# A change to a kernel

A Trainium2 kernel in Tile for eight cores. Each change is traced through the code before it is run; then its result is given, and at the end why.

## The inputs

From the reference program:

~~~python
kernel_name = 'mk_recurrent_d1_jaxref_r8_d90832'
~~~

The reference program's inputs, by name, type and shape, before any split over the cores:

~~~text
L0_attn_hidden_states: bfloat16 [8, 512, 128]
L0_attn_Wq: bfloat16 [128, 128]
L0_attn_bq: bfloat16 [128]
L0_attn_Wk: bfloat16 [128, 128]
L0_attn_bk: bfloat16 [128]
L0_attn_Wv: bfloat16 [128, 128]
L0_attn_bv: bfloat16 [128]
L0_attn_Wo: bfloat16 [384, 128]
L0_attn_bo: bfloat16 [128]
L0_attn_Wg: bfloat16 [128, 3]
L0_attn_bg: bfloat16 [3]
L0_attn_Wc: bfloat16 [512, 128]
L0_attn_bc: bfloat16 [128]
L0_attn_Ws: bfloat16 [128, 1]
L0_attn_bs: bfloat16 [1]
L0_ffn_Wq: bfloat16 [1024, 128]
L0_ffn_keys: bfloat16 [8, 32, 2, 64]
L0_ffn_W_down: bfloat16 [8192, 128]
L0_ffn_W_up: bfloat16 [8192, 128]
~~~

## The kernel

This version passes the check below.

~~~python
import numpy as np
import concourse.bass as bass
import concourse.tile as tile
from concourse import mybir
from concourse.kernels.custom_comms.mesh import tile_mesh_allgather_device
F = mybir.dt.float32
B = mybir.dt.bfloat16
H = mybir.dt.float16
A = mybir.AluOpType
AF = mybir.ActivationFunctionType
X = mybir.AxisListType.X
SCALE = float(1.0 / np.sqrt(8.0))
PAD = -60000.0
NE = 57
E0, A0, B0, V0, U0, NR = 32, 41, 57, 73, 89, 105
def input_shard_spec():
    return {"L0_attn_hidden_states": (("core_a", "core_b", "hbm"), None, None)}
def candidates():
    rows = [(2, 2), (2, 3), (2, 4), None, None, None, (4, 2), (3, 2), (3, 3)]
    rows += [(0, j) for j in range(16)]
    rows += [(i, 0) for i in range(1, 16)] + [None]
    rows += [(1, j) for j in range(1, 8)] + [None] * 3 + [(i, 1) for i in range(7, 1, -1)]
    assert len(rows) == NE
    return rows
def constants():
    idn = np.eye(128, dtype=np.float16)
    tri = (np.arange(128)[:, None] < np.arange(128)[None, :]).astype(np.float16)
    iota = np.broadcast_to(np.arange(64, dtype=np.float16), (128, 64))
    sel = np.zeros((256, NE), np.float16)
    for e, ij in enumerate(candidates()):
        if ij is not None:
            sel[ij[0] * 16 + ij[1], e] = 1.0
    sel = sel.reshape(2, 128, NE).transpose(1, 0, 2).reshape(128, 2 * NE)
    return np.concatenate([idn, tri, iota, sel], axis=1)
def window_mask():
    w = np.arange(4)[:, None]
    q = np.arange(128)[None, :]
    k = np.arange(80)[None, :]
    ind = (q // 32 == w).astype(np.float32)
    msk = np.where((k >= 16 * w) & (k < 16 * w + 32), 0.0, -1.0e30).astype(np.float32)
    return np.concatenate([ind, msk], axis=1)
def kernel(tc, ins, outs):
    nc = tc.nc
    out = outs[0]
    x = ins["L0_attn_hidden_states"]
    g = lambda n: ins["L0_attn_" + n]
    wdn, wup, wqf, keys = (ins["L0_ffn_" + n] for n in ("W_down", "W_up", "Wq", "keys"))
    ctab = constants()
    NCST = ctab.shape[1]
    cst = nc.inline_tensor(ctab, name="cst")
    wmk = nc.inline_tensor(window_mask(), name="wmk")
    mm = nc.tensor.matmul
    act = nc.scalar.activation
    vtt = nc.vector.tensor_tensor
    with tc.tile_pool(name="sb", bufs=1) as sb, tc.tile_pool(
        name="ps", bufs=8, space=bass.MemoryType.PSUM
    ) as psp:
        def T(name, shape, dt):
            return sb.tile(shape, dt, name=name)
        def bank(name, shape, dt=F):
            return psp.tile(shape, dt, name=name, tag="bank")
        nc.scalar.preload_act_table_set("natural_log_exp_and_others")
        xs = T("xs", [128, 4, 128], B)
        nc.sync.dma_start(
            out=xs[:].rearrange("p (a b) d -> p a (b d)", a=2),
            in_=x[0].rearrange("(a p b) d -> p a (b d)", a=2, b=2),
        )
        cs = T("cs", [128, NCST], H)
        nc.sync.dma_start(out=cs[:], in_=cst[:, :])
        keyn = T("keyn", [128, 2, 128], B)
        nc.sync.dma_start(
            out=keyn[:], in_=keys[:, :, :, :].rearrange("(a h) k p d -> (h k) a (p d)", a=2)
        )
        wqr = T("wqr", [128, 8, 128], B)
        wq_v = wqf[:, :].rearrange("(p h d) k -> p d h k", p=2, h=8)
        for p in range(2):
            nc.sync.dma_start(out=wqr[64 * p : 64 * p + 64], in_=wq_v[p])
        wa = T("wa", [128, 3, 128], B)
        for i, n in enumerate(("Wq", "Wk", "Wv")):
            nc.sync.dma_start(out=wa[:, i, :], in_=g(n)[:, :])
        wdr = T("wdr", [128, 2, 128], B)
        nc.sync.dma_start(out=wdr[:], in_=wdn[0:256, :].rearrange("(c r) d -> r c d", c=2))
        wur = T("wur", [128, 2, 128], B)
        nc.sync.dma_start(out=wur[:], in_=wup[0:256, :].rearrange("(c r) d -> r c d", c=2))
        wo = T("wo", [128, 3, 128], B)
        nc.sync.dma_start(out=wo[:], in_=g("Wo")[:, :].rearrange("(c d) k -> d c k", c=3))
        wc = T("wc", [128, 4, 128], B)
        nc.sync.dma_start(out=wc[:], in_=g("Wc")[:, :].rearrange("(c d) k -> d c k", c=4))
        wm = T("wm", [4, 208], F)
        nc.sync.dma_start(out=wm[:], in_=wmk[:, :])
        epsc = T("epsc", [128, 1], F)
        nc.vector.memset(epsc[:], 1e-5)
        ones = T("ones", [128, 128], H)
        nc.vector.memset(ones[:], 1.0)
        half = T("half", [128, 4], F)
        nc.vector.memset(half[:], -0.5)
        ws2 = T("ws2", [128, 2], B)
        nc.gpsimd.dma_start(out=ws2[:, 0:1], in_=g("Ws")[:, :])
        bcol = T("bcol", [128, 3], B)
        for i, n in enumerate(("bq", "bc", "bv")):
            nc.gpsimd.dma_start(out=bcol[:, i : i + 1], in_=g(n)[:].rearrange("(d o) -> d o", o=1))
        wg = T("wg", [128, 3], B)
        nc.gpsimd.dma_start(out=wg[:], in_=g("Wg")[:, :])
        brow = T("brow", [1, 132], B)
        nc.gpsimd.dma_start(out=brow[:, 128:131], in_=g("bg")[:].rearrange("(o d) -> o d", o=1))
        nc.gpsimd.dma_start(out=brow[:, 0:128], in_=g("bo")[:].rearrange("(o d) -> o d", o=1))
        idh, trih, ioh = cs[:, 0:128], cs[:, 128:256], cs[:, 256:320]
        selm = lambda c: cs[:, 320 + NE * c : 320 + NE * (c + 1)]
        st = T("st", [128, 4, 6], F)
        mv = T("mv", [128, 4, 2], F)
        lv = T("lv", [128, 4], F)
        rstd = T("rstd", [128, 4], F)
        xnh = T("xnh", [128, 4, 128], H)
        xth = T("xth", [128, 512], H)
        def ln_half(a):
            for c in (2 * a, 2 * a + 1):
                nc.vector.bn_stats(st[:, c, :], xs[:, c, :])
            for c in (2 * a, 2 * a + 1):
                nc.vector.bn_aggr(mv[:, c, :], st[:, c, :])
            s2 = slice(2 * a, 2 * a + 2)
            act(lv[:, s2], mv[:, s2, 1], AF.Ln, bias=epsc[:])
            act(rstd[:, s2], lv[:, s2], AF.Exp, scale=-0.5)
            for c in (2 * a, 2 * a + 1):
                nc.vector.tensor_scalar(
                    xnh[:, c, :], xs[:, c, :], mv[:, c, 0:1], rstd[:, c : c + 1], A.subtract, A.mult
                )
            xt_ps = bank(f"xt_ps{a}", [128, 2, 128])
            for b in range(2):
                mm(xt_ps[:, b, :], xnh[:, 2 * a + b, :], idh, start=True, stop=True)
            nc.scalar.copy(
                xth[:, 256 * a : 256 * a + 256].rearrange("d (p b) -> d b p", b=2), xt_ps[:]
            )
        def xtile(c):
            a, b = c // 2, c % 2
            return xth[:, 256 * a : 256 * a + 256].rearrange("d (p b) -> d b p", b=2)[:, b, :]
        ln_half(0)
        kt_ps = bank("kt_ps", [128, 256])
        for a in range(2):
            mm(kt_ps[:, 128 * a : 128 * a + 128], keyn[:, a, :], idh, start=True, stop=True)
        kt = T("kt", [128, 256], B)
        nc.scalar.copy(kt[:], kt_ps[:])
        mh = T("mh", [128, 32, 2, 8], H)
        for p in range(2):
            m_ps = bank(f"m_ps{p}", [128, 8, 32])
            for h in range(8):
                mm(
                    m_ps[:, h, :],
                    wqr[64 * p : 64 * p + 64, h, :],
                    kt[64 * p : 64 * p + 64, 32 * h : 32 * h + 32],
                    start=True,
                    stop=True,
                )
            nc.scalar.copy(mh[:, :, p, :].rearrange("q k h -> q h k"), m_ps[:])
        xab = []
        S_t = []
        for hf in range(2):
            xa = T(f"xa{hf}", [128, 32, 2, 2, 8], H)
            xb = T(f"xb{hf}", [128, 32, 2, 2, 8], H)
            xab.append((xa, xb))
            S = T(f"S{hf}", [128, NR, 16], H)
            S_t.append(S)
        def sims_half(hf):
            xa = xab[hf][0]
            for cc in range(2):
                c = 2 * hf + cc
                s_ps = bank(f"s_ps{c}", [128, 32, 2, 8])
                mm(
                    s_ps[:].rearrange("q k p h -> q (k p h)"),
                    xtile(c),
                    mh[:].rearrange("q k p h -> q (k p h)"),
                    start=True,
                    stop=True,
                )
                nc.scalar.copy(xa[:, :, :, cc, :], s_ps[:])
        sims_half(0)
        ln_half(1)
        sims_half(1)
        for S in S_t:
            for lo, n in ((35, 3), (72, 1), (80, 3)):
                nc.gpsimd.memset(S[:, lo : lo + n, :], PAD)
        def mirror(src, dst, n):
            v = src.rearrange("q (b n) l -> q b n l", n=n)
            w = dst.rearrange("q (b n) l -> q b n l", n=n)
            m = n // 2
            a0, a1 = v[:, :, 0:m, :], v[:, :, m:n, :][:, :, ::-1, :]
            vtt(w[:, :, 0:m, :], a0, a1, A.max)
            vtt(w[:, :, m:n, :][:, :, ::-1, :], a0, a1, A.min)
        def clean(src, dst, n):
            v = src.rearrange("q (b n) l -> q b n l", n=n)
            w = dst.rearrange("q (b n) l -> q b n l", n=n)
            m = n // 2
            vtt(w[:, :, 0:m, :], v[:, :, 0:m, :], v[:, :, m:n, :], A.max)
            vtt(w[:, :, m:n, :], v[:, :, 0:m, :], v[:, :, m:n, :], A.min)
        def sort_half(hf):
            cur, nxt = (t[:].rearrange("q k p c h -> q k (p c h)") for t in xab[hf])
            for n in (2, 4, 8, 16):
                mirror(cur, nxt, n)
                cur, nxt = nxt, cur
                k = n // 2
                while k > 1:
                    clean(cur, nxt, k)
                    cur, nxt = nxt, cur
                    k //= 2
            vtt(nxt[:, 0:16], cur[:, 0:16], cur[:, 16:32][:, ::-1, :], A.max)
            cur, nxt = nxt, cur
            for n in (16, 8, 4, 2):
                clean(cur[:, 0:16], nxt[:, 0:16], n)
                cur, nxt = nxt, cur
            return cur[:, 0:16]
        def cand_half(hf, srt, eng):
            S = S_t[hf]
            tt = eng.tensor_tensor
            sx, sy = srt[:, :, 0:16], srt[:, :, 16:32]
            def bc(ap, n):
                return ap.to_broadcast([128, n, 16])
            zy = lambda j, n=1: S[:, A0 + j : A0 + j + n]
            zx = lambda i, n=1: S[:, B0 - 1 + i : B0 - 1 + i + n]
            tt(S[:, A0 : A0 + 16], sy, bc(sy[:, 0:1], 16), A.subtract)
            tt(S[:, B0 : B0 + 15], sx[:, 1:16], bc(sx[:, 0:1], 15), A.subtract)
            tt(S[:, V0 : V0 + 7], zy(1, 7), bc(zx(1), 7), A.add)
            tt(S[:, V0 + 10 : V0 + 16], zx(2, 6)[:, ::-1], bc(zy(1), 6), A.add)
            tt(S[:, E0 : E0 + 3], zy(2, 3), bc(zx(2), 3), A.add)
            tt(S[:, E0 + 6 : E0 + 8], zx(3, 2)[:, ::-1], bc(zy(2), 2), A.add)
            tt(S[:, E0 + 8 : E0 + 9], zx(3), zy(3), A.add)
        def weights_half(hf):
            S = S_t[hf]
            ex = T(f"ex{hf}", [128, NE, 16], H)
            act(ex[:], S[:, E0 : E0 + NE], AF.Exp)
            W1 = T(f"W1{hf}", [128, 40, 16], H)
            W2 = T(f"W2{hf}", [128, 40, 16], H)
            K = T(f"K{hf}", [128, 48, 16], H)
            vtt(S[:, U0 : U0 + 16], S[:, A0 : A0 + 16], S[:, B0 : B0 + 16][:, ::-1], A.max)
            clean(S[:, V0 : V0 + 32], S[:, 0:32], 16)
            clean(S[:, 0:40], W1[:], 8)
            clean(W1[:], W2[:], 4)
            clean(W2[:], W1[:], 2)
            vtt(K[:, 0:16], W1[:, 0:16], W1[:, 16:32][:, ::-1], A.max)
            vtt(K[:, 16:24], K[:, 0:8], K[:, 8:16], A.min)
            clean(K[:, 16:24], K[:, 24:32], 8)
            clean(K[:, 24:32], K[:, 16:24], 4)
            clean(K[:, 16:24], K[:, 24:32], 2)
            nc.gpsimd.tensor_copy(K[:, 37:38], S[:, E0 + 8 : E0 + 9])
            vtt(K[:, 32:37], K[:, 26:31], W1[:, 32:37][:, ::-1], A.min)
            vtt(K[:, 38:42], K[:, 31:35], K[:, 34:38], A.max)
            vtt(K[:, 42:44], K[:, 38:40], K[:, 40:42], A.max)
            vtt(K[:, 44:45], K[:, 42:43], K[:, 43:44], A.max)
            mk = T(f"mk{hf}", [128, NE, 16], H)
            vtt(mk[:], S[:, E0 : E0 + NE], K[:, 44:45].to_broadcast([128, NE, 16]), A.is_ge)
            w = T(f"w{hf}", [128, NE, 16], H)
            vtt(w[:], ex[:], mk[:], A.mult)
            den = T(f"den{hf}", [128, 16], F)
            nc.vector.tensor_reduce(den[:], w[:].rearrange("q e l -> q l e"), axis=X, op=A.add)
            rd = T(f"rd{hf}", [128, 1, 16], H)
            with nc.allow_low_precision("softmax weights are held in fp16"):
                nc.vector.reciprocal(rd[:, 0, :], den[:])
            wn = T(f"wn{hf}", [128, NE, 2, 8], H)
            vtt(wn[:].rearrange("q e c h -> q e (c h)"), w[:], rd[:].to_broadcast([128, NE, 16]), A.mult)
            return wn
        idf = T("idf", [128, 128], F)
        nc.gpsimd.tensor_copy(idf[:], idh)
        nc.gpsimd.memset(ws2[:, 1:2], 1.0)
        wmb = T("wmb", [4, 208], B)
        nc.gpsimd.tensor_copy(wmb[:], wm[:])
        bcf = T("bcf", [128, 1], F)
        nc.gpsimd.tensor_copy(bcf[:], bcol[:, 1:2])
        srt0 = sort_half(0)
        cand_half(0, srt0, nc.gpsimd)
        wdu_ps = bank("wdu_ps", [128, 256])
        for c in range(2):
            mm(wdu_ps[:, 0:NE], wdr[:, c, :], selm(c), start=(c == 0), stop=(c == 1))
        for c in range(2):
            mm(wdu_ps[0:NE, 128:256], selm(c), wur[:, c, :], start=(c == 0), stop=(c == 1))
        wdt = T("wdt", [128, NE], B)
        nc.scalar.copy(wdt[:], wdu_ps[:, 0:NE])
        wu = T("wu", [NE, 128], B)
        nc.scalar.copy(wu[:], wdu_ps[0:NE, 128:256])
        ht_ps = bank("ht_ps", [NE, 512])
        mm(ht_ps[:], wdt[:], xth[:], start=True, stop=True)
        gt = T("gt", [NE, 512], F)
        act(gt[:], ht_ps[:], AF.Gelu)
        g_ps = bank("g_ps", [128, 4, 3])
        for c in range(4):
            mm(g_ps[:, c, :], ones[0:1, :], brow[:, 128:131], start=True, stop=False)
            mm(g_ps[:, c, :], xth[:, 128 * c : 128 * c + 128], wg[:], start=False, stop=True)
        gs = T("gs", [128, 4, 3], F)
        act(gs[:], g_ps[:], AF.Tanh, scale=0.5)
        sm = T("sm", [128, 10], F)
        nc.gpsimd.memset(sm[:], 1.0)
        nc.gpsimd.tensor_scalar(gs[:], gs[:], 0.5, 0.5, A.mult, A.add)
        gsum = T("gsum", [128, 4], F)
        nc.gpsimd.tensor_tensor(gsum[:], gs[:, :, 0], gs[:, :, 1], A.add)
        nc.gpsimd.tensor_tensor(gsum[:], gsum[:], gs[:, :, 2], A.add)
        nc.gpsimd.tensor_scalar(sm[:, 6:10], gsum[:], 1e-6, None, A.add)
        xr_ps = bank("xr_ps", [128, 4, 128])
        for c in range(4):
            mm(xr_ps[:, c, :], xs[:, c, :], idh, start=True, stop=True)
        xrt = T("xrt", [128, 4, 128], B)
        nc.scalar.copy(xrt[:], xr_ps[:])
        u_ps = bank("u_ps", [128, 8])
        for c in range(4):
            mm(u_ps[:, c : c + 1], xrt[:, c, :], ws2[:, 0:1], start=True, stop=True)
        mm(u_ps[:, 4:5], ones[:], ws2[:, 0:1], start=True, stop=True)
        ncol = T("ncol", [128, 6], F)
        nc.vector.tensor_copy(ncol[:, 4:5], u_ps[:, 4:5])
        nc.vector.scalar_tensor_tensor(
            ncol[:, 0:4], mv[:, :, 0], ncol[:, 4:5], u_ps[:, 0:4], A.mult, A.subtract
        )
        nc.gpsimd.tensor_tensor(ncol[:, 0:4], ncol[:, 0:4], rstd[:], A.mult)
        sc_ps = bank("sc_ps", [128, 512])
        for c in range(4):
            mm(
                sc_ps[:, 128 * c : 128 * c + 128],
                ncol[:, c : c + 1].to_broadcast([128, 128]),
                idf[:],
                start=True,
                stop=True,
            )
        lg = T("lg", [128, 4], F)
        junk = T("junk", [128, 512], H)
        for c in range(4):
            act(junk[:], sc_ps[:], AF.Sign, bias=ncol[:, c : c + 1], scale=-1.0, accum_out=lg[:, c : c + 1])
        mt = T("mt", [128, 2, 2], H)
        mtf = T("mtf", [128, 4], F)
        nc.vector.tensor_scalar(mt[:].rearrange("p a b -> p (a b)"), lg[:], -384.0, None, A.is_le)
        nc.vector.tensor_scalar(mtf[:], lg[:], -384.0, None, A.is_le)
        pos_ps = bank("pos_ps", [128, 2, 2])
        kw = dict(skip_group_check=True)
        mm(pos_ps[:], trih, mt[:, :, 0:1].to_broadcast([128, 2, 2]), start=True, stop=False, **kw)
        mm(pos_ps[:], trih, mt[:, :, 1:2].to_broadcast([128, 2, 2]), start=False, stop=False, **kw)
        for b in range(2):
            mm(pos_ps[:, 1, :], ones[:], mt[:, 0, b : b + 1].to_broadcast([128, 2]), start=False, stop=False, **kw)
        mm(pos_ps[:, :, 1], idh, mt[:, :, 0], start=False, stop=True, **kw)
        pos = T("pos", [128, 4], F)
        nc.vector.tensor_copy(pos[:], pos_ps[:].rearrange("p a b -> p (a b)"))
        sel = T("sel", [128, 4, 64], H)
        for c in range(4):
            nc.vector.tensor_scalar(
                sel[:, c, :], ioh, pos[:, c : c + 1], mtf[:, c : c + 1], A.is_equal, A.mult
            )
        wt_ps = bank("wt_ps", [128, 3, 128])
        for i in range(3):
            mm(wt_ps[:, i, :], wa[:, i, :], idh, start=True, stop=True)
        wt = T("wt", [128, 3, 128], B)
        nc.scalar.copy(wt[:], wt_ps[:])
        av_ps = bank("av_ps", [128, 512])
        wo_f = wo[:].rearrange("d c k -> d (c k)")
        mm(av_ps[:, 0:128], wt[:, 0, :], wt[:, 1, :], start=True, stop=True)
        mm(av_ps[:, 128:512], wt[:, 2, :], wo_f, start=True, stop=True)
        av = T("av", [128, 512], H)
        nc.scalar.copy(av[:], av_ps[:])
        qa = av[:, 0:128]
        vo_w = lambda i: av[:, 128 + 128 * i : 256 + 128 * i]
        cb_ps = bank("cb_ps", [128, 512])
        mm(cb_ps[:, 384:385], wt[:, 1, :], bcol[:, 0:1], start=True, stop=True)
        mm(cb_ps[0:1, 0:384], bcol[:, 2:3], wo_f, start=True, stop=True)
        cq = T("cq", [128, 1], F)
        nc.scalar.copy(cq[:], cb_ps[:, 384:385])
        bvo = T("bvo", [1, 384], H)
        nc.scalar.copy(bvo[:], cb_ps[0:1, 0:384])
        xc_ps = bank("xc_ps", [128, 512])
        for c in range(4):
            mm(xc_ps[:, 128:192], xnh[:, c, :], sel[:, c, :], start=(c == 0), stop=(c == 3))
        for r in range(4):
            mm(
                xc_ps[:, 0:128],
                wc[:, r, :],
                xth[:].rearrange("d (n r) -> d r n", r=4)[:, r, :],
                start=(r == 0),
                stop=(r == 3),
            )
        xc = T("xc", [128, 192], H)
        act(xc[:, 0:128], xc_ps[:, 0:128], AF.Identity, bias=bcf[:])
        nc.scalar.copy(xc[:, 128:192], xc_ps[:, 128:192])
        q_ps = bank("q_ps", [128, 512])
        mm(q_ps[:, 0:272], qa, xth[:, 0:272], start=True, stop=True)
        mm(q_ps[:, 272:464], qa, xc[:], start=True, stop=True)
        qw = T("qw", [128, 16, 32], H)
        act(qw[:, :, 0:16], q_ps[:, 0:256].rearrange("d (w i) -> d w i", i=16), AF.Identity, bias=cq[:])
        act(qw[:, :, 16:32], q_ps[:, 16:272].rearrange("d (w i) -> d w i", i=16), AF.Identity, bias=cq[:])
        qc = T("qc", [128, 192], H)
        act(qc[:], q_ps[:, 272:464], AF.Identity, bias=cq[:])
        vw_ps = bank("vw_ps", [80, 4, 128])
        for i in range(4):
            mm(vw_ps[:, i, :], ones[0:1, 0:80], bvo[:, 256:384], start=True, stop=False)
            mm(vw_ps[:, i, :], xth[:, 64 * i : 64 * i + 80], vo_w(2), start=False, stop=True)
        vw = T("vw", [80, 4, 128], H)
        nc.scalar.copy(vw[:], vw_ps[:])
        vc_ps = bank("vc_ps", [128, 2, 128])
        for i, (lo, n) in enumerate(((0, 128), (128, 64))):
            mm(vc_ps[0:n, i, :], ones[0:1, 0:n], bvo[:, 128 * i : 128 * i + 128], start=True, stop=False)
            mm(vc_ps[0:n, i, :], xc[:, lo : lo + n], vo_w(i), start=False, stop=True)
        vc = T("vc", [128, 2, 128], H)
        nc.scalar.copy(vc[:, 0, :], vc_ps[:, 0, :])
        nc.scalar.copy(vc[0:64, 1, :], vc_ps[0:64, 1, :])
        a_ps = bank("a_ps", [128, 512])
        for i in range(4):
            o = a_ps[:, 80 * i : 80 * i + 80]
            mm(o, wmb[:, 0:128], wmb[:, 128:208], start=True, stop=False)
            mm(
                o,
                qw[:, 4 * i : 4 * i + 4, :].rearrange("d w i -> d (w i)"),
                xth[:, 64 * i : 64 * i + 80],
                start=False,
                stop=True,
            )
        mm(a_ps[:, 320:448], qc[:, 0:128], xc[:, 0:128], start=True, stop=True)
        mm(a_ps[0:64, 448:512], qc[:, 128:192], xc[:, 128:192], start=True, stop=True)
        mx = T("mx", [128, 6], F)
        nc.gpsimd.memset(mx[:], 0.0)
        nc.vector.reduce_max(mx[:, 0:4], a_ps[:, 0:320].rearrange("q (g k) -> q g k", g=4), axis=X)
        nc.vector.reduce_max(mx[:, 4:5], a_ps[:, 320:448], axis=X)
        nc.vector.reduce_max(mx[0:64, 5:6], a_ps[0:64, 448:512], axis=X)
        nmx = T("nmx", [128, 6], F)
        nc.gpsimd.tensor_scalar(nmx[:], mx[:], -SCALE, None, A.mult)
        pr = T("pr", [128, 512], H)
        cuts = [(80 * i, 80, 128) for i in range(4)] + [(320, 128, 128), (448, 64, 64)]
        for i, (lo, n, rows) in enumerate(cuts):
            act(
                pr[0:rows, lo : lo + n],
                a_ps[0:rows, lo : lo + n],
                AF.Exp,
                bias=nmx[0:rows, i : i + 1],
                scale=SCALE,
                accum_out=sm[0:rows, i : i + 1],
            )
        rc = T("rc", [128, 10], F)
        nc.vector.reciprocal(rc[:], sm[:])
        fac = T("fac", [128, 6], F)
        ptt = nc.gpsimd.tensor_tensor
        ptt(fac[:, 0:4], rc[:, 0:4], rc[:, 6:10], A.mult)
        ptt(fac[:, 0:4], fac[:, 0:4], gs[:, :, 2], A.mult)
        ptt(fac[:, 4:6], rc[:, 4:6], gs[:, 0, 0:2], A.mult)
        ptt(fac[:, 4:6], fac[:, 4:6], rc[:, 6:7].to_broadcast([128, 2]), A.mult)
        pg = T("pg", [128, 512], H)
        for i, (lo, n, rows) in enumerate(cuts):
            nc.vector.tensor_scalar(
                pg[0:rows, lo : lo + n], pr[0:rows, lo : lo + n], fac[0:rows, i : i + 1], None, A.mult
            )
        pt_ps = bank("pt_ps", [128, 704], H)
        for i in range(4):
            nc.tensor.transpose(pt_ps[0:80, 128 * i : 128 * i + 128], pg[:, 80 * i : 80 * i + 80], idh)
        nc.tensor.transpose(pt_ps[:, 512:640], pg[:, 320:448], idh)
        nc.tensor.transpose(pt_ps[0:64, 640:704], pg[0:64, 448:512], idh[0:64, 0:64])
        pt = T("pt", [128, 704], H)
        nc.scalar.copy(pt[0:80, 0:512], pt_ps[0:80, 0:512])
        nc.scalar.copy(pt[:, 512:640], pt_ps[:, 512:640])
        nc.scalar.copy(pt[0:64, 640:704], pt_ps[0:64, 640:704])
        y_ps = bank("y_ps", [128, 4, 128])
        for c in range(4):
            a, b = c // 2, c % 2
            o = y_ps[:, c, :]
            mm(o, ones[0:1, :], brow[:, 0:128], start=True, stop=False, **kw)
            mm(o, xtile(c), idh, start=False, stop=False, **kw)
            even = lambda lo, n, rows: pt[0:rows, lo : lo + n].rearrange("k (p b) -> k b p", b=2)[:, b, :]
            if a == 0:
                mm(y_ps[0:64, c, :], even(512, 128, 128), vc[:, 0, :], start=False, stop=False, **kw)
                mm(y_ps[0:32, c, :], even(640, 64, 64), vc[0:64, 1, :], start=False, stop=False, **kw)
            for s in range(2):
                gi = 2 * a + s
                mm(
                    y_ps[64 * s : 64 * s + 64, c, :], even(128 * gi, 128, 80), vw[:, gi, :],
                    start=False, stop=(s == 1), **kw,
                )
        st2 = T("st2", [128, 4, 6], F)
        mv2 = T("mv2", [128, 4, 2], F)
        rs2 = T("rs2", [128, 4], F)
        for c in range(4):
            nc.vector.bn_stats(st2[:, c, :], y_ps[:, c, :])
            nc.vector.bn_aggr(mv2[:, c, :], st2[:, c, :])
        nc.gpsimd.tensor_scalar(rs2[:], mv2[:, :, 1], 4e-6, None, A.add)
        nc.gpsimd.tensor_tensor(rs2[:], rs2[:], half[:], A.pow)
        nc.gpsimd.tensor_scalar(rs2[:], rs2[:], 0.5, None, A.mult)
        nb2 = T("nb2", [128, 4], F)
        nc.gpsimd.tensor_tensor(nb2[:], mv2[:, :, 0], rs2[:], A.mult)
        nc.gpsimd.tensor_scalar(nb2[:], nb2[:], -1.0, None, A.mult)
        sh = T("sh", [128, 4, 128], H)
        for c in range(4):
            act(sh[:, c, :], y_ps[:, c, :], AF.Identity, bias=nb2[:, c : c + 1], scale=rs2[:, c : c + 1])
        srt1 = sort_half(1)
        cand_half(1, srt1, nc.vector)
        def final_half(hf, wn):
            res = T(f"res{hf}", [128, 2, 128], B)
            wt_acc = bank(f"wt_acc{hf}", [NE, 2, 128])
            for cc in range(2):
                for h in range(8):
                    mm(wt_acc[:, cc, :], wn[:, :, cc, h], idh, start=(h == 0), stop=(h == 7))
            at = T(f"at{hf}", [NE, 2, 128], H)
            vtt(
                at[:], wt_acc[:],
                gt[:, 256 * hf : 256 * hf + 256].rearrange("e (p b) -> e b p", b=2), A.mult,
            )
            f_ps = bank(f"f_ps{hf}", [128, 2, 128])
            for cc in range(2):
                mm(f_ps[:, cc, :], at[:, cc, :], wu[:], start=True, stop=True)
            th = T(f"th{hf}", [128, 2, 128], H)
            act(th[:], f_ps[:], AF.Tanh, scale=0.5)
            u = T(f"u{hf}", [128, 2, 128], H)
            nc.vector.scalar_tensor_tensor(u[:], th[:], 1.0, f_ps[:], A.add, A.mult)
            sl = slice(2 * hf, 2 * hf + 2)
            v = T(f"v{hf}", [128, 2, 128], H)
            vtt(v[:], u[:], sh[:, sl, :], A.mult)
            vtt(res[:], v[:], xs[:, sl, :], A.add)
            every = T(f"every{hf}", [128, 8, 256], B)
            tile_mesh_allgather_device(
                tc, every[:], res[:].rearrange("p c d -> p (c d)"), "R p f -> S p R f",
                replica_groups=[list(range(8))],
            )
            nc.sync.dma_start(
                out=out[:, 256 * hf : 256 * hf + 256, :].rearrange("r (p b) d -> p r (b d)", b=2),
                in_=every[:],
            )
        wn0 = weights_half(0)
        final_half(0, wn0)
        wn1 = weights_half(1)
        final_half(1, wn1)
~~~

## The check

Each version is built for the chip and then run in the instruction-level simulator with its race detector on. The run must end, and the outputs must be finite and agree with the reference within bounds. A version can fail by a data race, a semaphore race, a deadlock, NaN or inf, wrong values, a read of memory that it has not written, or a refusal by the build. The simulator fills memory that was never written with NaN and refuses most reads of bytes that still belong to an earlier tile. Tile gives a tile its slot at its first write; tiles of one tag take their slots in the order in which the code first writes them, while other ready work may be reordered; a deadlock over slots is found when the kernel is built. The race detector takes semaphore waits and drains, with what follows from them, as order. Queue order serves between TensorE's matmuls and transposes, except in the row-tile case below; on another engine it does not order a compute instruction's write after an earlier compute instruction's read, whatever the distance. It also counts as data races, when nothing orders them, two engines on one PSUM bank and 32-partition quadrant, reads included; two matmuls from different row tiles of one tiling mode into one bank and quadrant; and two Pool instructions in which different Q7 cores both read or both write the same 16 partitions, the cores being counted from each operand's start partition. A wait on an engine's compute instruction covers its earlier compute instructions. Most reads of SBUF or PSUM bytes last written under another tensor's name are refused, padding included.

## Change 1, to the kernel above

~~~diff
--- before.py
+++ after.py
@@ -2,7 +2,11 @@
 import concourse.bass as bass
 import concourse.tile as tile
 from concourse import mybir
-from concourse.kernels.custom_comms.mesh import tile_mesh_allgather_device
+from concourse.libnrt import (
+    PhysicalAddress,
+    get_dma_mask_from_physical,
+    logical_to_physical_core_id,
+)
 F = mybir.dt.float32
 B = mybir.dt.bfloat16
 H = mybir.dt.float16
@@ -500,16 +504,47 @@
             v = T(f"v{hf}", [128, 2, 128], H)
             vtt(v[:], u[:], sh[:, sl, :], A.mult)
             vtt(res[:], v[:], xs[:, sl, :], A.add)
-            every = T(f"every{hf}", [128, 8, 256], B)
-            tile_mesh_allgather_device(
-                tc, every[:], res[:].rearrange("p c d -> p (c d)"), "R p f -> S p R f",
-                replica_groups=[list(range(8))],
-            )
+            return res
+        every = [T(f"every{hf}", [128, 8, 256], B) for hf in range(2)]
+        def send_half(cc, hf, res):
+            sem = cc.sems[hf]
+            for arm in tc.SwitchCoreId([mybir.EngineType.Pool], n=128):
+                rank = arm.logical % 8
+                first = arm.logical - rank
+                dst = logical_to_physical_core_id(first, arm.node_id_4, trn_type="TRN2")
+                pa = PhysicalAddress.from_phys(dst, node_id=arm.node_id_4)
+                mask = get_dma_mask_from_physical(int(arm) % 128, dst)
+                cc.remote_dma(
+                    every[hf][:, rank, :],
+                    res[:].rearrange("p c d -> p (c d)"),
+                    remote_sem=sem,
+                    dma_engine_mask=mask,
+                    pid=pa.pnc,
+                    routing_id=pa.rid,
+                )
+                if rank == 0:
+                    total = sum(
+                        bin(
+                            get_dma_mask_from_physical(
+                                logical_to_physical_core_id(first + r, arm.node_id_4, trn_type="TRN2"), dst
+                            )
+                        ).count("1")
+                        for r in range(8)
+                    )
+                    cc.wait_inc(sem, total, acquire=[every[hf][:]])
+        def store_half(hf):
             nc.sync.dma_start(
                 out=out[:, 256 * hf : 256 * hf + 256, :].rearrange("r (p b) d -> p r (b d)", b=2),
-                in_=every[:],
-            )
-        wn0 = weights_half(0)
-        final_half(0, wn0)
-        wn1 = weights_half(1)
-        final_half(1, wn1)
+                in_=every[hf][:],
+            )
+        with tc.collective(
+            replica_groups=[list(range(8))], shared_outs=[e[:] for e in every], sems=2
+        ) as cc:
+            wn0 = weights_half(0)
+            res0 = final_half(0, wn0)
+            send_half(cc, 0, res0)
+            store_half(0)
+            wn1 = weights_half(1)
+            res1 = final_half(1, wn1)
+            send_half(cc, 1, res1)
+            store_half(1)
~~~

### Trace

1. The diff, hunk by hunk.
 - Imports: the `tile_mesh_allgather_device` import goes; three `concourse.libnrt` names replace it.
 - `final_half`: its `every` tile, its gather and its store go, and it returns `res`.
 - `every`: now a list of two `[128, 8, 256]` bf16 tiles, still named `every0` and `every1`.
 - `send_half`: a Pool switch over core ids, one `remote_dma` into `every[hf][:, rank, :]` on core `first`, and a `wait_inc` under `if rank == 0`.
 - `store_half`: the old store as a function, from SP.
 - The tail: both halves run inside `tc.collective(..., sems=2)`.
 PSUM banks, the tag `bank` and all arithmetic are untouched.

2. Names and space. `np`, `bass`, `tile` and `mybir` stay imported, and the removed helper has no remaining caller. Each `every` is 8 × 256 × 2 = 4096 bytes per partition. The two names existed before at the same size, so the visible tiles do not grow. The removed helper's internal buffers are not printed. This closes.

3. Operand shapes. `res[:].rearrange("p c d -> p (c d)")` is `[128, 256]` bf16. `every[hf][:, rank, :]` is `[128, 256]` bf16 at byte offset 512 × rank in each partition: rank 0 at 0, rank 3 at 1536, rank 7 at 3584, ending at 4096. Partitions come from dim 0 alone, there is no cast, and both ends are SBUF. The eight slices tile the row exactly, so no two senders overlap. Shapes close.

4. The destination by hand. For `arm.logical` 0, rank is 0 and first is 0. For 3, rank is 3 and first is 0. For 7, rank is 7 and first is 0. For an arm 13 of a later group, rank is 5 and first is 8. In every arm `dst` is the physical id of `first`. Each sender issues one `remote_dma` per half, and all eight aim at the same core. The old call gathered with the pattern `"R p f -> S p R f"` over a group of eight; the printed new code instead sends to one S only. This is a change of what is delivered, carried to step 7.

5. Semaphore count. Could the wait on rank 0 pass early or never? Sender r uses `mask = get_dma_mask_from_physical(int(arm) % 128, dst)`; the receiver sums the bit counts of the same function over r = 0..7, with the source obtained from `logical_to_physical_core_id`. If the two spell the same physical id, total equals the sum of the engines that post. If each mask had 16 bits, this would be 128, and the wait would need all of them. The Trainium skill's DMA page says that participating engines finish independently and only the full count shows that all data landed. Half 0 uses `cc.sems[0]` and half 1 `cc.sems[1]`, so an increment of one half cannot fill the other's wait. The internals of `wait_inc` are not printed. Nothing in the printed lines makes the count mismatch.

6. Source lifetime and order on rank 0. Does anything overwrite `res0` while its send is in flight? `res0` and `res1` are separate names in a pool with `bufs=1`, each written once by `vtt(res[:], v[:], xs[:, sl, :], A.add)`, so no later write reaches the source. The send reads `res` after that write, an ordinary tile dependence. On rank 0, `cc.wait_inc(sem, total, acquire=[every[hf][:]])` names exactly the bytes that `store_half` reads; the store is traced after it. Rank 0 closes: its eight slices have arrived before the SP store.

7. The other ranks. Who writes `every0` on rank 3 before its store? Take its arm: `rank = 3`, `dst` = core 0, one `remote_dma` out. The write lands in core 0's SBUF at byte 1536 of the row. `if rank == 0` is false, so there is no wait either. Then `store_half(0)` stands outside the switch and outside any rank test: `in_=every[hf][:]` reads all `[128, 8, 256]` on rank 3. Its possible writers are listed: its own send goes to core 0; ranks 0, 1, 2 and 4 to 7 also send to core 0; there is no memset, no copy and no local DMA into `every`. So all 4096 bytes per partition on rank 3 are unwritten.

8. Could `shared_outs=[e[:] for e in every]` fill them? It declares the tiles as targets for the peers; no printed data movement goes with it. Could the symbolic trace count the `remote_dma` output as a write, so that the build accepts the store? It may, since the destination access pattern is `every[hf]`; that would order the instructions, but would put no bytes into rank 3's memory. The simulator fills such memory with NaN, and the read is of memory never written.

9. Last trip. Rank 7 behaves as rank 3 does: its slice goes to byte 3584 on core 0, and its local `every0` and `every1` are then stored to all of `out`. Rank 0 alone stores valid data. Could only rank 0's output count? The printed lines give no output shard spec and no such restriction; the earlier version delivered the full result on all ranks. Even then, the seven other cores still issue the unwritten read.

10. Forecast. Semaphore counts, shapes and the rank 0 order show no fault. The unwritten `every` on ranks 1 to 7 is certain on every schedule, and the first `store_half(0)` meets it. The failure expected is a read of memory never written; a report as NaN in the output is the near alternative. A pass remains possible only if those cores' reads and outputs are disregarded.

Verdict before the run: it reads memory that it has not written, or goes out of bounds (chance of passing: 23 in 100).

### Result

The version read memory that it had not written, or went out of bounds.

~~~text
concourse.bass_interp.WorkerFailure: Worker process crashed during simulation: 6 (exit code 1), 8 (exit code 1)
Worker 6 raised RuntimeError: Attempt to read data for sbuf tensor every0_526 (id: 75) accessed memory that's uninitialized
(The other workers' errors are in this exception's `raised`, and on stderr.)
~~~

## Trying a fix

Step 7 of the trace found this: every send goes to core `first`, while `store_half(0)` reads all of `every0` on every rank. Worker 6's message names `every0_526` (id 75) as uninitialized; worker 8 also exited with code 1, its text not shown. `every1` shares the fault through `send_half`, so each sender must address all eight ranks and each rank must acquire its count.

~~~diff
--- before.py
+++ after.py
@@ -512,25 +512,24 @@
                 rank = arm.logical % 8
                 first = arm.logical - rank
-                dst = logical_to_physical_core_id(first, arm.node_id_4, trn_type="TRN2")
-                pa = PhysicalAddress.from_phys(dst, node_id=arm.node_id_4)
-                mask = get_dma_mask_from_physical(int(arm) % 128, dst)
-                cc.remote_dma(
-                    every[hf][:, rank, :],
-                    res[:].rearrange("p c d -> p (c d)"),
-                    remote_sem=sem,
-                    dma_engine_mask=mask,
-                    pid=pa.pnc,
-                    routing_id=pa.rid,
+                phys = [
+                    logical_to_physical_core_id(first + r, arm.node_id_4, trn_type="TRN2")
+                    for r in range(8)
+                ]
+                for dst in phys:
+                    pa = PhysicalAddress.from_phys(dst, node_id=arm.node_id_4)
+                    mask = get_dma_mask_from_physical(int(arm) % 128, dst)
+                    cc.remote_dma(
+                        every[hf][:, rank, :],
+                        res[:].rearrange("p c d -> p (c d)"),
+                        remote_sem=sem,
+                        dma_engine_mask=mask,
+                        pid=pa.pnc,
+                        routing_id=pa.rid,
+                    )
+                total = sum(
+                    bin(get_dma_mask_from_physical(src, phys[rank])).count("1")
+                    for src in phys
                 )
-                if rank == 0:
-                    total = sum(
-                        bin(
-                            get_dma_mask_from_physical(
-                                logical_to_physical_core_id(first + r, arm.node_id_4, trn_type="TRN2"), dst
-                            )
-                        ).count("1")
-                        for r in range(8)
-                    )
-                    cc.wait_inc(sem, total, acquire=[every[hf][:]])
+                cc.wait_inc(sem, total, acquire=[every[hf][:]])
         def store_half(hf):
             nc.sync.dma_start(
~~~

Each rank now receives eight disjoint 512-byte slices per partition in both halves, and its store waits for the mask bits of all eight senders. No tile is added. The risks are a mask whose bit count differs from what the remote write posts, eight sends in each arm filling a descriptor ring, and differing totals across arms, which the join pads up. These weigh less than the certain unwritten read that is removed. Chance of passing: 72 in 100.

The patched version passed the check.

The run confirms that with eight sends per arm and a count on every rank, the stores read written bytes and the outputs agree; the patched version was not run on a chip. The patch cures the fault and keeps the hand-written sends, the masks and one semaphore per half. It gives up the single receiver: each arm now issues eight sends per half, as the kernel needs for full output on every core.

## Why change 1 failed

The rule comes from the check's text: a version can fail by a read of memory that it has not written, and the simulator fills such memory with NaN. It is judged on each core, so a slice written on one core counts for nothing on another.

The wait could not have helped: `cc.wait_inc` announces a count and orders later accesses of the `acquire=` buffer. It moves no bytes. Before the change, `tile_mesh_allgather_device` delivered the full `every` tile on each core ahead of that core's store.

On a chip, cores 1 to 7 would copy whatever their SBUF held into their `out`, so their outputs would be garbage (not run). Whether anyone consumes those outputs is not printed.

The trace in hindsight. The forecast was right. Step 7 decided it: it listed every possible writer of `every0` on a core other than rank 0, found none, and saw that the store stood outside the rank test. Step 8 rightly noted that declaring the tiles in `shared_outs` puts no bytes there. The result settles step 8's doubt whether the build accepts the store: it did, and the simulator refused the read. Step 9's question whether only rank 0's output counts stays open, since the patched version fills `every` on all ranks. Step 5 left the internals of `wait_inc` and the match of the masks open. The failing run's message says nothing on them; the patched version forms its counts by the same function on every rank, and its run ended with no race reported.

To carry over. When an all-gather is replaced by hand-written sends, check on each core that every byte a later read of the receive buffer takes has been written on that core, by a send to it or by the core itself. Where a core receives nothing and writes nothing there, the read must sit under a rank condition that leaves that core out.
